# A change to a kernel

A Trainium2 kernel in Tile. Each change is traced through the code before it is run; then its result is given, and at the end why.

## The inputs

The reference program's inputs, by name, type and shape:

~~~text
L0_attn_a_x: float32 [4, 512, 256]
L0_attn_a_qkv_w: float32 [16, 48]
L0_attn_a_conv_w0: float32 [8, 1, 3, 3]
L0_attn_a_conv_b0: float32 [8]
L0_attn_a_conv_w1: float32 [8, 1, 3, 3]
L0_attn_a_conv_b1: float32 [8]
L0_attn_a_proj_w: float32 [16, 16]
L0_attn_a_proj_b: float32 [16]
L0_attn_a_ln_w: float32 [16]
L0_attn_a_ln_b: float32 [16]
L0_attn_b_w_qkv: float32 [768, 256]
L0_attn_b_b_qkv: float32 [768]
L0_ffn_gate_W_packed: int32 [2048, 128]
L0_ffn_gate_scales: float32 [2048, 8]
L0_ffn_up_W_packed: int32 [2048, 128]
L0_ffn_up_scales: float32 [2048, 8]
L0_ffn_down_W_packed: int32 [256, 1024]
L0_ffn_down_scales: float32 [256, 64]
~~~

## The kernel

This version passes the check below. Parts that the changes do not touch are left out, as marked.

~~~python
from contextlib import ExitStack
import numpy as np
import concourse.bass as bass
import concourse.tile as tile
from concourse import mybir
from concourse.masks import make_identity
from concourse._compat import with_exitstack
F32 = mybir.dt.float32
F16 = mybir.dt.float16
I32 = mybir.dt.int32
AF = mybir.ActivationFunctionType
ALU = mybir.AluOpType
AX = mybir.AxisListType
P = 128
B, H, W = 4, 512, 256
C = 16
HEADS, HD = 16, 16
MLP = 2048
NH = MLP // P
EPS = 1e-5
MASK = -1e30
def bcast(ap, axis, n):
    shape = list(ap.shape)
    shape.insert(axis, n)
    return ap.unsqueeze(axis).broadcast_to(shape)
# ... lines 26 to 51 left out
):
    nc = tc.nc
    PE_ONLY = {mybir.EngineType.PE}
    const = ctx.enter_context(tc.tile_pool(name="const", bufs=1, side="left"))
    wpool = ctx.enter_context(tc.tile_pool(name="wffn", bufs=1, side="left"))
    dram = ctx.enter_context(tc.tile_pool(name="dram", bufs=2, space=bass.MemoryType.DRAM))
    side = ctx.enter_context(tc.tile_pool(name="ps2", bufs=2, space=bass.MemoryType.PSUM))
    single = ctx.enter_context(tc.tile_pool(name="ps1", bufs=1, space=bass.MemoryType.PSUM))
    fbank = ctx.enter_context(tc.tile_pool(name="ps3", bufs=3, space=bass.MemoryType.PSUM))
    def pair(name):
        return side.tile([P, 2, 512], F32, tag="pair", name=name)
    def one(name):
        return single.tile([P, 512], F32, tag="one", name=name)
    ident = const.tile([P, P], F32, name="ident")
    make_identity(nc, ident)
    mhalf = const.tile([P, 8], F32, name="mhalf")
    nc.vector.memset(mhalf, -0.5)
    X = [const.tile([P, 4, W], F32, name=f"X{b}") for b in range(B)]
    Wf = {
        name: [[wpool.tile([P, 512], F32, name=f"{name}{par}_{q}") for q in range(4)] for par in range(2)]
        for name in ("g", "u", "d")
    }
    def inv_root(dst, var, scale=1.0):
        n = dst.shape[-1]
        nc.gpsimd.tensor_scalar(dst, var, scale, EPS, ALU.mult, ALU.add)
        nc.gpsimd.tensor_tensor(dst, dst, mhalf[:, 0:n], ALU.pow)
    def newton_root(y, var, t, scale):
        nc.vector.tensor_scalar(var, var, scale, EPS, ALU.mult, ALU.add)
        nc.vector.tensor_scalar(t.bitcast(I32), var.bitcast(I32), 1, None, ALU.logical_shift_right)
        nc.vector.tensor_scalar(y.bitcast(I32), t.bitcast(I32), -1.0, float(0x5F3759DF), ALU.mult, ALU.add)
        for _ in range(3):
            nc.vector.tensor_tensor(t, y, y, ALU.mult)
            nc.vector.scalar_tensor_tensor(t, t, -0.5, var, ALU.mult, ALU.mult)
            nc.vector.scalar_tensor_tensor(y, t, 1.5, y, ALU.add, ALU.mult)
    def window_consts(aw):
        c = {}
        wrep = aw.tile([P, 48], F32, name="wrep")
        nc.scalar.dma_start(out=wrep, in_=qkv_w.unsqueeze(0).broadcast_to([8, C, 48]))
        prep = aw.tile([P, C], F32, name="prep")
        nc.scalar.dma_start(out=prep, in_=proj_w.unsqueeze(0).broadcast_to([8, C, C]))
        sh = aw.tile([P, 3, 8], F32, name="sh")
        nc.scalar.dma_start(out=sh, in_=shift)
        cw = aw.tile([P, 2, 3, 3, 8], F32, name="cw")
        for k, src in enumerate((conv_w0, conv_w1)):
            nc.scalar.dma_start(
                out=cw[:, k].rearrange("p a b c -> p (a b c)"), in_=src.broadcast_to([P, 72])
            )
        lnw = aw.tile([P, C], F32, name="lnw")
        nc.gpsimd.dma_start(out=lnw, in_=ln_w.broadcast_to([P, C]))
        lnb = aw.tile([P, 4], F32, name="lnb")
        for c4 in range(4):
            nc.gpsimd.dma_start(
                out=lnb[32 * c4 : 32 * c4 + 32, :],
                in_=ln_b.rearrange("o (i c) -> o i c", c=4)[:, :, c4].broadcast_to([32, 4]),
            )
        cbcol = aw.tile([C, 1], F32, name="cbcol")
# ... lines 108 to 111 left out
        pbrow = aw.tile([1, C], F32, name="pbrow")
        nc.gpsimd.dma_start(out=pbrow, in_=proj_b)
        ones = aw.tile([C, P], F32, name="ones")
        nc.vector.memset(ones, 1.0)
        halves = aw.tile([P, 64, 2], F32, name="halves")
        iv = ident.rearrange("p (n t) -> p n t", t=2)
        nc.vector.tensor_tensor(halves[:, :, 0], iv[:, :, 0], iv[:, :, 1], ALU.add)
        nc.vector.tensor_scalar(halves[:, :, 0], halves[:, :, 0], 0.5, None, ALU.mult)
        nc.vector.tensor_copy(halves[:, :, 1], halves[:, :, 0])
        c.update(lnw=lnw, lnb=lnb, halves=halves.rearrange("p n t -> p (n t)"))
        yield c
        bw = aw.tile([P, 7, 8, 8], F32, name="bw")
        nc.vector.tensor_tensor(
            bw[:, 0:6],
            bcast(bcast(sh[:, 1, :], 1, 6), 3, 8),
            bcast(wrep.rearrange("p (g d) -> p g d", d=8), 2, 8),
            ALU.mult,
        )
        wc = aw.tile([P, 2, 3, 8], F32, name="wc")
        nc.vector.tensor_tensor(wc[:, 0], cw[:, 0, 1, :, :], bcast(wrep[:, 32:40], 1, 3), ALU.mult)
        nc.vector.tensor_tensor(wc[:, 1], cw[:, 1, :, 1, :], bcast(wrep[:, 40:48], 1, 3), ALU.mult)
        def spread(dst, mask, w8):
            nc.vector.tensor_tensor(dst, bcast(mask, 2, 8), bcast(w8, 1, 8), ALU.mult)
        spread(bw[:, 6], sh[:, 1, :], wc[:, 0, 1, :])
        for t in (0, 2):
            near = aw.tile([P, 8, 8], F32, name=f"near{t}")
            spread(near, sh[:, t, :], wc[:, 0, t, :])
            nc.vector.tensor_tensor(bw[:, 6], bw[:, 6], near, ALU.add)
        taps = aw.tile([P, 3, 8, 8], F32, name="taps")
        for t in range(3):
            spread(taps[:, t], sh[:, 1, :], wc[:, 1, 2 - t, :])
        c.update(bw=bw.rearrange("p g j d -> p (g j d)"), taps=taps.rearrange("p t j d -> p (t j d)"))
        yield c
        pm = aw.tile([P, 1], F32, name="pm")
        nc.vector.tensor_reduce(pm, prep, AX.X, ALU.add)
        nc.vector.tensor_scalar(pm, pm, 1.0 / C, None, ALU.mult)
        nc.vector.tensor_scalar(prep, prep, pm, None, ALU.subtract)
        pw = aw.tile([P, 8, C], F32, name="pw")
        nc.vector.tensor_tensor(pw, bcast(sh[:, 1, :], 2, C), bcast(prep, 1, 8), ALU.mult)
        bm = aw.tile([1, 1], F32, name="bm")
        nc.vector.tensor_reduce(bm, pbrow, AX.X, ALU.add)
        nc.vector.tensor_scalar(bm, bm, 1.0 / C, None, ALU.mult)
        nc.vector.tensor_scalar(pbrow, pbrow, bm, None, ALU.subtract)
        cbm = aw.tile([C, P], F32, name="cbm")
        nc.vector.tensor_scalar(cbm, ones, cbcol, None, ALU.mult)
        ps = one("pbp")
        nc.tensor.matmul(ps[:, 0:C], cbm, prep[0:C, :], start=True, stop=False)
        nc.tensor.matmul(ps[:, 0:C], ones[0:1, :], pbrow, start=False, stop=True)
        pb = aw.tile([P, C], F32, name="pb")
        nc.vector.tensor_copy(pb, ps[:, 0:C])
        c.update(pb=pb, pw=pw.rearrange("p j c -> p (j c)"))
        yield c
    def window_load(a2, b):
        xa = a2.tile([P, 8, P], F32, tag="xa", name=f"xa{b}")
        for s in range(8):
            eng = nc.sync if s % 2 == 0 else nc.scalar
            eng.dma_start(
                out=xa[:, s, :],
                in_=x[b].rearrange("(i s r) (h w) -> s i (r h) w", s=8, r=4, h=2)[s],
            )
        nc.sync.dma_start(out=X[b], in_=x[b].rearrange("(i p) w -> p i w", p=P))
        return xa
    def window_front(a1, a2, c, b, y, state):
        mv = a1.tile([P, 8, 2], F32, tag="mv", name=f"mva{b}")
        for s in range(8):
            st = a2.tile([P, 6], F32, tag="st", name=f"sta{b}_{s}")
            nc.vector.bn_stats(st, y[:, s, :])
            nc.vector.bn_aggr(mv[:, s, :], st)
        yield 3.5
        ps = one(f"pm{b}")
        mm = ps[:, 0:16].rearrange("p (s t) -> p s t", t=2)
        nc.tensor.matmul(ps[:, 0:16], c["halves"], mv.rearrange("p s t -> p (s t)"), start=True, stop=True)
        mean = a1.tile([P, 8], F32, tag="mean", name=f"mean{b}")
        nc.vector.tensor_scalar(mean, mm[:, :, 0], -1.0, None, ALU.mult)
        off = a1.tile([P, 8], F32, tag="off", name=f"off{b}")
        nc.vector.tensor_tensor(off, mv[:, :, 0], mean, ALU.add)
        nc.vector.tensor_tensor(off, off, off, ALU.mult)
        nc.vector.tensor_tensor(off, off, mm[:, :, 1], ALU.add)
        rs = a1.tile([P, 8], F32, tag="rs", name=f"rsa{b}")
        inv_root(rs, off)
        nc.gpsimd.tensor_tensor(mean, mean, rs, ALU.mult)
        for s in range(8):
            nc.scalar.activation(
                y[:, s, :], y[:, s, :], AF.Identity, bias=mean[:, s : s + 1], scale=rs[:, s : s + 1]
            )
        yield 5.5
        ps = pair(f"yTp{b}")
        for s in range(8):
            nc.tensor.transpose(ps[:, s // 4, (s % 4) * P : (s % 4 + 1) * P], y[:, s, :], ident)
        yT = a1.tile([P, 8, P], F32, tag="yT", name=f"yT{b}")
        nc.scalar.copy(yT.rearrange("p s q -> p (s q)"), ps.rearrange("p a q -> p (a q)"))
        yield 1.5
        T = a2.tile([P, 8, 8, 8, 8], F32, tag="T", name=f"T{b}")
        lp = one(f"lepe{b}")
        for u in range(4):
            ps = pair(f"qkv{b}_{u}")
            for a in range(2):
                s = 2 * u + a
                nc.tensor.matmul(ps[:, a, 0:448], yT[:, s, :], c["bw"], start=True, stop=True)
                t0, t1 = (1 if s == 0 else 0), (2 if s == 7 else 3)
                nc.tensor.matmul(
                    lp[:, (s - 1 + t0) * 64 : (s - 1 + t1) * 64],
                    yT[:, s, :],
                    c["taps"][:, t0 * 64 : t1 * 64],
                    start=s == 0,
                    stop=s == 7,
                    skip_group_check=True,
                )
            nc.scalar.copy(
                T[:, 0:7, 2 * u : 2 * u + 2].rearrange("p g a j d -> p g a (j d)"),
                ps[:, :, 0:448].rearrange("p a (g e) -> p g a e", g=7),
            )
            yield 0.5
        nc.scalar.copy(T[:, 7].rearrange("p s j d -> p (s j d)"), lp)
        state[b] = (y, T)
    def window_middle(a1, a2, c, b, state, fill=iter(())):
        y, T = state[b]
        att = a1.tile([P, 8, 8, C], F32, tag="att", name=f"att{b}")
        state[b] = (y, att)
        scale = 8.0 ** -0.5
        for br in (1, 0):
            def win(g):
                return T[:, g] if br == 0 else T[:, g].rearrange("p s j d -> p j s d")
            qv, kv, vv, lv = win(br), win(2 + br), win(4 + br), win(6 + br)
            av = (att if br == 0 else att.rearrange("p s j c -> p j s c"))[:, :, :, 8 * br : 8 * br + 8]
            sc = a1.tile([P, 64, 8], F32, tag="sc", name=f"sc{b}_{br}")
            for hf in range(2):
                tmp = a2.tile([P, 4, 8, 8, 8], F32, tag="tmp", name=f"tq{b}_{br}_{hf}")
                for k4 in range(4):
                    nc.vector.tensor_tensor(tmp[:, k4], qv, bcast(kv[:, :, 4 * hf + k4, :], 2, 8), ALU.mult)
                nc.vector.tensor_reduce(
                    sc[:, :, 4 * hf : 4 * hf + 4].rearrange("p w k -> p k w"),
                    tmp.rearrange("p k w q d -> p k (w q) d"),
                    AX.X,
                    ALU.add,
                )
                yield 4.9
            mx = a1.tile([P, 64], F32, tag="mx", name=f"mx{b}_{br}")
            nc.vector.tensor_reduce(mx, sc, AX.X, ALU.max)
            nc.vector.tensor_tensor(sc, sc, bcast(mx, 2, 8), ALU.subtract)
            nc.scalar.activation(sc, sc, AF.Exp, scale=scale)
            next(fill, None)
            sm = a1.tile([P, 64], F32, tag="sm", name=f"sm{b}_{br}")
            nc.vector.tensor_reduce(sm, sc, AX.X, ALU.add)
            nc.vector.reciprocal(sm, sm)
            nc.vector.tensor_tensor(sc, sc, bcast(sm, 2, 8), ALU.mult)
            yield 4.5
            scq = sc.rearrange("p (w q) k -> p w q k", w=8)
            for hf in range(2):
                ws = slice(4 * hf, 4 * hf + 4)
                tmp = a2.tile([P, 8, 4, 8, 8], F32, tag="tmp", name=f"tv{b}_{br}_{hf}")
                for k in range(8):
                    nc.vector.tensor_tensor(
                        tmp[:, k], bcast(scq[:, ws, :, k], 3, 8), bcast(vv[:, ws, k, :], 2, 8), ALU.mult
                    )
                nc.vector.tensor_tensor(tmp[:, 0:4], tmp[:, 0:4], tmp[:, 4:8], ALU.add)
                nc.vector.tensor_tensor(tmp[:, 0:2], tmp[:, 0:2], tmp[:, 2:4], ALU.add)
                nc.vector.tensor_tensor(tmp[:, 0], tmp[:, 0], tmp[:, 1], ALU.add)
                nc.vector.tensor_tensor(av[:, ws], tmp[:, 0], lv[:, ws], ALU.add)
                yield 5.3
    def window_back(a1, a2, c, b, state, hf):
        y, att = state[b]
        s4 = slice(4 * hf, 4 * hf + 4)
        attf = att.rearrange("p s j c -> p s (j c)")
        n = f"{b}_{hf}"
        if hf == 0:
            state[b, "zx"] = a1.tile([P, 4, W], F32, tag="zx", name=f"zx{b}")
        zx = state[b, "zx"]
        pss = pair(f"aTp{n}")
        ps = pss[:, 0, :]
        for s in range(4):
            nc.tensor.transpose(ps[:, s * P : (s + 1) * P], attf[:, 4 * hf + s], ident)
        aT = a1.tile([P, 4, P], F32, tag="aT", name=f"aT{n}")
        nc.scalar.copy(aT.rearrange("p s q -> p (s q)"), ps)
        yield 1.0
        ps = pss[:, 1, :]
        for s in range(4):
            nc.tensor.matmul(ps[:, s * P : (s + 1) * P], aT[:, s, :], c["pw"], start=True, stop=True)
        pr = a1.tile([P, 32, C], F32, tag="pr", name=f"pr{n}")
        nc.vector.tensor_tensor(pr, ps.rearrange("p (n c) -> p n c", c=C), bcast(c["pb"], 1, 32), ALU.add)
        sq = a2.tile([P, 32, C], F32, tag="sq", name=f"sqa{n}")
        nc.scalar.activation(sq, pr, AF.Square)
        ss = a2.tile([P, 32], F32, tag="ss", name=f"ss{n}")
        nc.vector.tensor_reduce(ss, sq, AX.X, ALU.add)
        root = a2.tile([P, 2, 32], F32, tag="root", name=f"root{n}")
        newton_root(root[:, 0], ss, root[:, 1], 1.0 / C)
        nc.vector.tensor_tensor(pr, pr, bcast(root[:, 0], 2, C), ALU.mult)
        nc.vector.tensor_tensor(pr, pr, bcast(c["lnw"], 1, 32), ALU.mult)
        z = a2.tile([P, 8, 4, C], F32, tag="sq", name=f"z{n}")
        nc.vector.tensor_tensor(
            z.rearrange("p j s c -> p s j c"),
            pr.rearrange("p (s j) c -> p s j c", s=4),
            y[:, s4].rearrange("p s (j c) -> p s j c", c=C),
            ALU.add,
        )
        yield 7.5
        ps = pair(f"zT{n}")
        for j in range(8):
            nc.tensor.transpose(
                ps[0:64, j // 4, (j % 4) * P : (j % 4 + 1) * P], z[:, j].rearrange("p s c -> p (s c)"), ident
            )
        zs = a2.tile([64, P, 8], F32, tag="zs", name=f"zs{n}")
        for k, copy in ((0, nc.scalar.copy), (1, nc.vector.tensor_copy)):
            copy(
                zs[:, :, 4 * k : 4 * k + 4].rearrange("q p j -> q j p"),
                ps[0:64, k, :].rearrange("q (j p) -> q j p", p=P),
            )
        for s in range(4):
            for cg in range(4):
                q = s * C + 4 * cg
                (nc.sync if cg % 2 == 0 else nc.scalar).dma_start(
                    out=zx[hf::2, cg, 64 * s : 64 * s + 64],
                    in_=zs[q : q + 4].rearrange("q (i e) j -> q i (e j)", i=16),
                )
        if hf == 1:
            yield 4.5
            for i in range(4):
                nc.vector.scalar_tensor_tensor(
                    X[b][:, i, :], zx[:, i, :], c["lnb"][:, i : i + 1], X[b][:, i, :], ALU.add, ALU.add
                )
            yield 0.0
        else:
            yield 1.5
    def dequant(take, temp):
        mats = {"g": (gate_p, gate_s), "u": (up_p, up_s), "d": (down_p, down_s)}
        for at, n in enumerate(("g0", "u0", "g1", "u1", "d0", "d1", "g2", "u2", "g3", "u3", "d2", "d3")):
            name, q = n[0], int(n[1])
            src, scl = mats[name]
            cols = slice(q * 512, (q + 1) * 512)
            pk = take(I32, f"pk{n}", at < 6, 0)
            nc.sync.dma_start(out=pk, in_=src[:, cols])
            sb = take(F32, f"sb{n}", at < 6, 1)
            for k in range(8):
                eng = nc.sync if k % 2 == 0 else nc.scalar
                eng.dma_start(out=sb[16 * k : 16 * k + 16, :], in_=scl[k : k + 1, cols].broadcast_to([16, 512]))
            w = temp.tile([P, 512], I32, tag="dw", name=f"dw{n}")
            nc.vector.tensor_scalar(w, pk, 12, 0x000F0000, ALU.logical_shift_left, ALU.bitwise_and)
            nc.vector.scalar_tensor_tensor(w, pk, 15, w, ALU.bitwise_and, ALU.bitwise_or)
            v = pk
            nc.vector.scalar_tensor_tensor(v, w, 3, w, ALU.logical_shift_left, ALU.bitwise_or)
            nc.vector.tensor_scalar(
                v, v, 9, 0x8E008E00 - (1 << 32), ALU.logical_shift_left, ALU.bitwise_and
            )
            halves16 = v.bitcast(F16).rearrange("p (n t) -> p n t", t=2)
            for par in range(2):
                nc.vector.scalar_tensor_tensor(
                    Wf[name][par][q], halves16[:, :, par], 16384.0, sb, ALU.mult, ALU.mult
                )
            yield 2.9
    def norm_rows(pool, b, name, out, first=4.5):
        xb = X[b]
        mv = pool.tile([P, 4, 2], F32, tag="mv", name=f"mv_{name}")
        for i in range(4):
            st = pool.tile([P, 6], F32, tag="st", name=f"st_{name}_{i}")
            nc.vector.bn_stats(st, xb[:, i, :])
            nc.vector.bn_aggr(mv[:, i, :], st)
        rs = pool.tile([P, 4], F32, tag="rs", name=f"rs_{name}")
        inv_root(rs, mv[:, :, 1])
        xT = pool.tile([P, 2, 512], F32, tag="xT", name=f"xT_{name}", bufs=3)
        ps = pair(f"xTp_{name}")
        for i in range(4):
            xn = pool.tile([P, 2, P], F32, tag="xn", name=f"xn_{name}_{i}")
            nc.vector.tensor_scalar(
                xn,
                xb[:, i, :].rearrange("p (j par) -> p par j", par=2),
                mv[:, i, 0:1],
                rs[:, i : i + 1],
                ALU.subtract,
                ALU.mult,
            )
            yield first if i == 0 else 0.6
            for par in range(2):
                nc.tensor.transpose(ps[:, par, i * P : (i + 1) * P], xn[:, par, :], ident)
        nc.scalar.copy(xT, ps)
        out.append(xT)
        yield 1.3
    def ffn(pool, ipool, b, xT, name, tanh, last):
        for half in range(2):
            inter = []
            for n in range(8 * half, 8 * half + 8):
                q, o = n // 4, (n % 4) * P
                pg = fbank.tile([P, 512], F32, tag="ps", name=f"pg_{name}_{n}")
                for par in range(2):
                    nc.tensor.matmul(
                        pg, Wf["g"][par][q][:, o : o + P], xT[:, par, :], start=par == 0, stop=par == 1
                    )
                gs = pool.tile([P, 512], F32, tag="gs", name=f"gs_{name}_{n}")
                if tanh:
                    nc.scalar.copy(gs, pg)
                    g2 = pool.tile([P, 512], F32, tag="g2", name=f"g2_{name}_{n}")
                    nc.scalar.activation(g2, gs, AF.Square, scale=0.044715 ** 0.5)
                    nc.vector.scalar_tensor_tensor(g2, g2, 1.0, gs, ALU.add, ALU.mult)
                    nc.scalar.activation(g2, g2, AF.Tanh, scale=0.7978845608028654)
                else:
                    nc.scalar.activation(gs, pg, AF.Gelu_apprx_tanh)
                yield
                pu = fbank.tile([P, 512], F32, tag="ps", name=f"pu_{name}_{n}")
                for par in range(2):
                    nc.tensor.matmul(
                        pu, Wf["u"][par][q][:, o : o + P], xT[:, par, :], start=par == 0, stop=par == 1
                    )
                it = ipool.tile([P, 512], F32, tag="it", name=f"it_{name}_{n}")
                if tanh:
                    gu = pool.tile([P, 512], F32, tag="gu", name=f"gu_{name}_{n}")
                    nc.vector.scalar_tensor_tensor(gu, pu, 0.5, gs, ALU.mult, ALU.mult)
                    nc.vector.scalar_tensor_tensor(it, g2, 1.0, gu, ALU.add, ALU.mult)
                else:
                    nc.vector.tensor_tensor(it, pu, gs, ALU.mult)
                inter.append(it)
                yield
            for i in range(4):
                po = fbank.tile([P, 512], F32, tag="ps", name=f"po_{name}_{half}_{i}")
                for k in range(8):
                    n = 8 * half + k
                    j, par = n // 2, n % 2
                    nc.tensor.matmul(
                        po[:, 0:W],
                        inter[k][:, i * P : (i + 1) * P],
                        Wf["d"][par][j // 2][:, (j % 2) * W : (j % 2 + 1) * W],
                        start=k == 0,
                        stop=k == 7,
                    )
                    if k % 4 == 3:
                        yield
                nc.vector.tensor_tensor(X[b][:, i, :], po[:, 0:W], X[b][:, i, :], ALU.add)
                if last and half == 1:
                    nc.sync.dma_start(out=out[b, i * P : (i + 1) * P, :], in_=X[b][:, i, :])
    def causal_consts(bc, c):
        wqk_t = bc.tile([P, 2, 2, HEADS, HD], F32, name="wqk_t")
        wv_t = bc.tile([P, 2, 256], F32, name="wv_t")
        nc.sync.dma_start(out=wv_t, in_=wv)
        bv_t = bc.tile([P, 256], F32, name="bv_t")
        nc.scalar.dma_start(out=bv_t, in_=bv.broadcast_to([P, 256]))
        bias_t = bc.tile([P, 512], F32, name="bias_t")
        rt = bc.tile([P, 4, 4, 32], F32, name="rt")
        mask = bc.tile([P, 512], F32, name="mask")
# ... lines 448 to 452 left out
        sq = bc.tile([P, 4, HEADS, 32], F32, name="sq")
        nc.vector.memset(sq, 0.0)
        sk = [bc.tile([P, HEADS, 32], F32, name=f"sk{i}") for i in range(2)]
# ... lines 456 to 458 left out
        V = bc.tile([P, 4, HEADS, 32], F32, name="V")
        nc.vector.memset(V, 0.0)
        nc.vector.memset(V[:, :, :, HD : HD + 1], 1.0)
        with tc.tile_pool(name="prep", bufs=1, side="left") as prep_pool:
            rows = prep_pool.tile([32, 4, 512], F32, name="rope_rows")
            nc.sync.dma_start(out=rows, in_=rope[0:32])
            brow = prep_pool.tile([1, 2, HEADS, HD], F32, name="brow")
# ... lines 466 to 472 left out
            for kind in range(2):
                w = prep_pool.tile([P, 2, HEADS, 32], F32, name=f"wraw{kind}")
# ... lines 475 to 478 left out
            one_row = prep_pool.tile([1, P], F32, name="one_row")
# ... lines 480 to 496 left out
        c.update(wqk=wqk_t, wv=wv_t, bv=bv_t, bias=bias_t, rt=rt, mask=mask, sq=sq, sk=sk, V=V)
    def causal_attention(b1, b2, b4, c, b, xT):
        sq, sk, v, rt = c["sq"], c["sk"], c["V"], c["rt"]
        qT = b1.tile([P, 4, 512], F32, tag="qT", name=f"qT{b}")
        kT = b1.tile([P, 4, 512], F32, tag="kT", name=f"kT{b}")
        def project(i):
            ps = pair(f"qkv_b{b}_{i}")
            rows = slice(i * P, (i + 1) * P)
            for par in range(2):
                nc.tensor.matmul(
                    ps[:, 0, :], xT[:, par, rows], c["wqk"][:, :, par], start=par == 0, stop=par == 1
                )
            for par in range(2):
                nc.tensor.matmul(
                    ps[:, 1, 0:256], xT[:, par, rows], c["wv"][:, par, :], start=par == 0, stop=par == 1
                )
            qb = b2.tile([P, 2, HEADS, HD], F32, tag="qb", name=f"qb{b}_{i}")
            nc.vector.tensor_tensor(qb.rearrange("p k h d -> p (k h d)"), ps[:, 0, :], c["bias"], ALU.add)
            nc.vector.tensor_tensor(
                v[:, i, :, 0:HD],
                ps[:, 1, 0:256].rearrange("p (h d) -> p h d", d=HD),
                c["bv"].rearrange("p (h d) -> p h d", d=HD),
                ALU.add,
            )
            for kind, dst in ((0, sq[:, i]), (1, sk[i % 2])):
                cos, sin = rt[:, 2 * kind, i, 0:HD], rt[:, 2 * kind + 1, i, 0:HD]
                turned = b4.tile([P, HEADS, 2, 8], F32, tag="turned", name=f"turned{b}_{i}_{kind}")
                for half in range(2):
                    nc.gpsimd.tensor_tensor(
                        turned[:, :, half],
                        qb[:, kind, :, 8 - 8 * half : 16 - 8 * half],
                        bcast(sin[:, 8 * half : 8 * half + 8], 1, HEADS),
                        ALU.mult,
                    )
                straight = b2.tile([P, HEADS, HD], F32, tag="straight", name=f"straight{b}_{i}_{kind}")
                nc.vector.tensor_tensor(straight, qb[:, kind], bcast(cos, 1, HEADS), ALU.mult)
                nc.vector.tensor_tensor(
                    dst[:, :, 0:HD], straight, turned.rearrange("p h a d -> p h (a d)"), ALU.add
                )
        def turn(i):
            rows = slice(i * P, (i + 1) * P)
            ps = pair(f"qkT{b}_{i}")
            for kind, src in ((0, sq[:, i]), (1, sk[i % 2])):
                flat = src.rearrange("p h d -> p (h d)")
                for g in range(4):
                    nc.tensor.transpose(ps[:, kind, g * P : (g + 1) * P], flat[:, g * P : (g + 1) * P], ident)
            nc.scalar.copy(qT[:, :, rows], ps[:, 0, :].rearrange("p (g q) -> p g q", g=4))
            nc.scalar.copy(kT[:, :, rows], ps[:, 1, :].rearrange("p (g q) -> p g q", g=4))
# ... lines 545 to 552 left out
        def maxima(g, tiles):
# ... lines 554 to 569 left out
            for hl in range(4):
                for i, at, n in places:
                    h = 4 * g + hl
                    junk = b2.tile([P, 512], F32, tag="junk", name=f"junk{b}_{i}_{h}")
# ... lines 574 to 591 left out
        def weights(g, tiles):
# ... lines 593 to 606 left out
            for k in range(2):
                e = b4.tile([P, 2, 512], F32, tag="e", name=f"e{b}_{g}_{tiles[0]}_{k}")
# ... lines 609 to 620 left out
        def values(g, tiles):
            if tiles[0] == 0:
                outs[g] = one(f"o{b}_{g}")
            for kt in tiles:
                n = 512 - kt * P
                for hl in range(4):
                    h0 = 32 * hl
                    e, at = es[g, kt, hl // 2]
                    nc.tensor.matmul(
                        outs[g][h0 : h0 + 32, kt * P : 512],
                        v[:, kt, 4 * g + hl, :],
                        e[:, hl % 2, at : at + n],
                        start=kt == 0,
                        stop=kt == 3,
                    )
            if tiles[-1] == 3:
                oT = b2.tile([P, 512], F32, tag="oT", name=f"oT{b}_{g}")
                nc.vector.tensor_copy(oT, outs[g])
                outs[g] = oT
        def finish(g):
# ... lines 641 to 644 left out
            inv = b2.tile([P, 4, 4], F32, tag="inv", name=f"inv{b}_{g}")
            nc.vector.reciprocal(inv, got[:, :, :, HD])
            o = b2.tile([P, 4, 4, HD], F32, tag="o", name=f"on{b}_{g}")
# ... lines 648 to 673 left out
    def weave(main, work, share):
        with tc.manual_schedule(engines=PE_ONLY):
            owed = 0.0
            for w in work:
                owed += w * share
                while owed >= 1.72:
                    owed -= 1.72
                    next(main, None)
            for _ in main:
                pass
    def last_on(engine):
        return next(i for i in reversed(nc.cur_bb.bb.instructions) if i.engine == engine)
    def drain(work):
        for _ in work:
            pass
    def along(work, other):
        for w in work:
            yield w + next(other, 0.0)
        for w in other:
            yield w
    def between(work, other):
        for w in work:
            yield w
            next(other, None)
        yield from other
    got, state = [], {}
    with ExitStack() as left:
        aw = left.enter_context(tc.tile_pool(name="aw", bufs=1, side="left"))
        a1 = left.enter_context(tc.tile_pool(name="a1", bufs=1, side="left"))
        a2 = left.enter_context(tc.tile_pool(name="a2", bufs=2, side="left"))
        f1 = ctx.enter_context(tc.tile_pool(name="f1", bufs=2, side="right"))
        i1 = ctx.enter_context(tc.tile_pool(name="i1", bufs=10, side="right"))
        def take(dt, name, early, k):
            pool, tag = (i1, "it") if early else (f1, ("g2", "gu")[k])
            return pool.tile([P, 512], dt, tag=tag, name=name)
        xa = window_load(a2, 0)
        made = window_consts(aw)
        words = dequant(take, a1)
        with tc.manual_schedule(engines={mybir.EngineType.PE, mybir.EngineType.DVE}):
            wconst = next(made)
            front = window_front(a1, a2, wconst, 0, xa, state)
            next(front)
            next(front)
            next(made)
            next(words)
            next(words)
            next(front)
            next(words)
            next(words)
            drain(front)
            y1 = window_load(a2, 1)
            middle = window_middle(a1, a2, wconst, 0, state, words)
            next(middle)
            next(made)
            for _ in range(8):
                next(middle)
            backs = [window_back(a1, a2, wconst, 0, state, hf) for hf in range(2)]
            next(backs[0])
            next(middle)
            next(backs[0])
            next(backs[1])
            next(backs[0])
            next(backs[1])
            front = window_front(a1, a2, wconst, 1, y1, state)
            next(backs[1])
            next(front)
            for step in backs + [middle]:
                drain(step)
            drain(norm_rows(f1, 0, "f0", got))
        for eng in (mybir.EngineType.DVE, mybir.EngineType.SP, mybir.EngineType.Activation):
            left.enter_context(tc.issue_after(last_on(eng)))
        def beside_window(b):
            middle = window_middle(a1, a2, wconst, b, state)
            if b == 1:
                yield from front
                middle = along(middle, words)
            other = iter(())
            if b + 1 < B:
                other = window_front(a1, a2, wconst, b + 1, window_load(a2, b + 1), state)
            yield from between(middle, other)
            for hf in range(2):
                yield from window_back(a1, a2, wconst, b, state, hf)
            yield from norm_rows(f1, b, f"f{b}", got)
        for b in range(3):
            weave(ffn(f1, i1, b, got[b], f"f{b}", False, False), beside_window(b + 1), 0.8 if b == 0 else 1.0)
    bc = ctx.enter_context(tc.tile_pool(name="bc", bufs=1, side="left"))
    cc, got2, mine, mem = {}, [], [], {}
    def beside_causal(b):
        if b == 0:
            yield from causal_consts(bc, cc)
            mem["b1"] = ctx.enter_context(tc.tile_pool(name="b1", bufs=1, side="left"))
            mem["b2"] = ctx.enter_context(tc.tile_pool(name="b2", bufs=2, side="left"))
            mem["b4"] = ctx.enter_context(tc.tile_pool(name="b4", bufs=4, side="left"))
            yield from norm_rows(f1, b, f"b{b}", mine)
        yield from causal_attention(mem["b1"], mem["b2"], mem["b4"], cc, b, mine[b])
        yield from norm_rows(f1, b, f"s{b}", got2)
        if b + 1 < B:
            yield from norm_rows(f1, b + 1, f"b{b + 1}", mine, 0.6)
    weave(ffn(f1, i1, 3, got[3], "f3", True, False), beside_causal(0), 0.85)
    for b in range(3):
        weave(ffn(f1, i1, b, got2[b], f"s{b}", True, True), beside_causal(b + 1), 0.9)
    weave(ffn(f1, i1, 3, got2[3], "s3", False, True), iter(()), 1.0)
def _constants():
    p = np.arange(P)[:, None, None] // C
    t = np.arange(3)[None, :, None]
    j = np.arange(8)[None, None, :]
    shift = (p == j + t - 1).astype(np.float32)
    inv = (1.0 / 10000.0 ** (np.arange(0, HD, 2, dtype=np.float32) / np.float32(HD))).astype(np.float32)
# ... lines 782 to 785 left out
    for half, sign in ((0, -1.0), (1, 1.0)):
# ... lines 787 to 792 left out
def _lay_out(inp):
# ... lines 794 to 797 left out
    turn = np.r_[8:16, 0:8]
# ... lines 799 to 809 left out
    def hidden(a):
        return asc(a.reshape(8, P, 2, -1).transpose(3, 0, 2, 1).reshape(-1, MLP))
    conv_b = np.concatenate([np.tile(got["attn_a_conv_b0"], 8), np.tile(got["attn_a_conv_b1"], 8)])
# ... lines 813 to 833 left out
def kernel(**inputs):
# ... lines 835 to 842 left out
    for name, a in laid.items():
        arrays[f"in_{name}_dram"] = a
        args.append(nc.dram_tensor(f"in_{name}_dram", a.shape, _mybir.dt.from_np(a.dtype), kind="ExternalInput").ap())
    args.append(nc.dram_tensor("out_0_dram", (B, H, W), _mybir.dt.float32, kind="ExternalOutput").ap())
# ... lines 847 to 851 left out
~~~

## The check

Each version is built for the chip and then run in the instruction-level simulator with its race detector on. The run must end, and the outputs must be finite and agree with the reference within bounds. A version can fail by a data race, a semaphore race, a deadlock, NaN or inf, wrong values, a read of memory that it has not written, or a refusal by the build. The simulator fills memory that was never written with NaN and refuses most reads of bytes that still belong to an earlier tile. Tile gives a tile its slot at its first write; tiles of one tag take their slots in the order in which the code first writes them, while other ready work may be reordered; a deadlock over slots is found when the kernel is built.

## Change 1, to the kernel above

~~~diff
--- before.py
+++ after.py
@@ -118,7 +118,7 @@
         nc.vector.tensor_tensor(halves[:, :, 0], iv[:, :, 0], iv[:, :, 1], ALU.add)
         nc.vector.tensor_scalar(halves[:, :, 0], halves[:, :, 0], 0.5, None, ALU.mult)
         nc.vector.tensor_copy(halves[:, :, 1], halves[:, :, 0])
-        c.update(lnw=lnw, lnb=lnb, halves=halves.rearrange("p n t -> p (n t)"))
+        c.update(lnb=lnb, halves=halves.rearrange("p n t -> p (n t)"))
         yield c
         bw = aw.tile([P, 7, 8, 8], F32, name="bw")
         nc.vector.tensor_tensor(
@@ -147,7 +147,12 @@
         nc.vector.tensor_scalar(pm, pm, 1.0 / C, None, ALU.mult)
         nc.vector.tensor_scalar(prep, prep, pm, None, ALU.subtract)
         pw = aw.tile([P, 8, C], F32, name="pw")
-        nc.vector.tensor_tensor(pw, bcast(sh[:, 1, :], 2, C), bcast(prep, 1, 8), ALU.mult)
+        nc.vector.tensor_tensor(
+            pw.rearrange("p j (c i) -> p j c i", c=4),
+            bcast(bcast(sh[:, 1, :], 2, 4), 3, 4),
+            bcast(prep.rearrange("p (i c) -> p c i", c=4), 1, 8),
+            ALU.mult,
+        )
         bm = aw.tile([1, 1], F32, name="bm")
         nc.vector.tensor_reduce(bm, pbrow, AX.X, ALU.add)
         nc.vector.tensor_scalar(bm, bm, 1.0 / C, None, ALU.mult)
@@ -158,19 +163,21 @@
         nc.tensor.matmul(ps[:, 0:C], cbm, prep[0:C, :], start=True, stop=False)
         nc.tensor.matmul(ps[:, 0:C], ones[0:1, :], pbrow, start=False, stop=True)
         pb = aw.tile([P, C], F32, name="pb")
-        nc.vector.tensor_copy(pb, ps[:, 0:C])
-        c.update(pb=pb, pw=pw.rearrange("p j c -> p (j c)"))
+        nc.vector.tensor_copy(pb.rearrange("p (c i) -> p c i", c=4), ps[:, 0:C].rearrange("p (i c) -> p c i", c=4))
+        lnp = aw.tile([P, C], F32, name="lnp")
+        nc.vector.tensor_copy(lnp.rearrange("p (c i) -> p c i", c=4), lnw.rearrange("p (i c) -> p c i", c=4))
+        c.update(lnw=lnp, pb=pb, pw=pw.rearrange("p j c -> p (j c)"))
         yield c
-    def window_load(a2, b):
+    def window_load(a2, b, eng=None):
         xa = a2.tile([P, 8, P], F32, tag="xa", name=f"xa{b}")
         for s in range(8):
-            eng = nc.sync if s % 2 == 0 else nc.scalar
-            eng.dma_start(
+            (nc.sync if s % 2 == 0 else eng or nc.sync).dma_start(
                 out=xa[:, s, :],
                 in_=x[b].rearrange("(i s r) (h w) -> s i (r h) w", s=8, r=4, h=2)[s],
             )
+        return xa
+    def rows_load(b):
         nc.sync.dma_start(out=X[b], in_=x[b].rearrange("(i p) w -> p i w", p=P))
-        return xa
     def window_front(a1, a2, c, b, y, state):
         mv = a1.tile([P, 8, 2], F32, tag="mv", name=f"mva{b}")
         for s in range(8):
@@ -224,114 +231,160 @@
             yield 0.5
         nc.scalar.copy(T[:, 7].rearrange("p s j d -> p (s j d)"), lp)
         state[b] = (y, T)
-    def window_middle(a1, a2, c, b, state, fill=iter(())):
+    def window_middle(a1, a2, c, b, state):
         y, T = state[b]
         att = a1.tile([P, 8, 8, C], F32, tag="att", name=f"att{b}")
         state[b] = (y, att)
         scale = 8.0 ** -0.5
-        for br in (1, 0):
-            def win(g):
-                return T[:, g] if br == 0 else T[:, g].rearrange("p s j d -> p j s d")
-            qv, kv, vv, lv = win(br), win(2 + br), win(4 + br), win(6 + br)
-            av = (att if br == 0 else att.rearrange("p s j c -> p j s c"))[:, :, :, 8 * br : 8 * br + 8]
-            sc = a1.tile([P, 64, 8], F32, tag="sc", name=f"sc{b}_{br}")
+        def half(hf):
+            return slice(4 * hf, 4 * hf + 4)
+        def flat(t):
+            return t.rearrange("p a b c -> p (a b c)")
+        def scores(br):
+            sc = a1.tile([P, 8, 8, 8], F32, tag="sc", name=f"sc{b}_{br}")
             for hf in range(2):
-                tmp = a2.tile([P, 4, 8, 8, 8], F32, tag="tmp", name=f"tq{b}_{br}_{hf}")
-                for k4 in range(4):
-                    nc.vector.tensor_tensor(tmp[:, k4], qv, bcast(kv[:, :, 4 * hf + k4, :], 2, 8), ALU.mult)
+                tmp = a1.tile([P, 4, 8, 64], F32, tag="tmp", name=f"tq{b}_{br}_{hf}")
+                if br == 0:
+                    nc.vector.tensor_tensor(
+                        tmp.rearrange("p w k (q d) -> p (w k) q d", d=8),
+                        bcast(T[:, 0, half(hf)].rearrange("p w q d -> p w (q d)"), 2, 8).rearrange(
+                            "p w k (q d) -> p w k q d", d=8),
+                        bcast(T[:, 2, half(hf)].rearrange("p w k d -> p (w k) d"), 2, 8),
+                        ALU.mult,
+                    )
+                else:
+                    nc.vector.tensor_tensor(
+                        tmp,
+                        bcast(flat(T[:, 1]), 1, 4),
+                        bcast(T[:, 3, half(hf)].rearrange("p k j d -> p k (j d)"), 2, 8),
+                        ALU.mult,
+                    )
+                dst = sc[:, half(hf)].rearrange("p w q k -> p w k q") if br == 0 else (
+                    sc[:, :, :, half(hf)].rearrange("p s j k -> p k s j"))
                 nc.vector.tensor_reduce(
-                    sc[:, :, 4 * hf : 4 * hf + 4].rearrange("p w k -> p k w"),
-                    tmp.rearrange("p k w q d -> p k (w q) d"),
-                    AX.X,
+                    dst, tmp.rearrange("p a b (c d) -> p a b c d", d=8), AX.X, ALU.add
+                )
+                yield 4.6
+            mx = a1.tile([P, 64], F32, tag="mx", name=f"mx{b}_{br}")
+            sk = sc.rearrange("p s j k -> p (s j) k")
+            nc.vector.tensor_reduce(mx, sk, AX.X, ALU.max)
+            nc.vector.tensor_tensor(sk, sk, bcast(mx, 2, 8), ALU.subtract)
+            order = "p s j k -> p s k j" if br == 0 else "p s j k -> p k s j"
+            e = a2.tile([P, 8, 8, 8], F32, tag="ek", name=f"ek{b}_{br}")
+            nc.scalar.activation(e, sc.rearrange(order), AF.Exp, scale=scale)
+            state[b, br] = e
+            yield 1.4
+        def values(br):
+            e = state[b, br]
+            sm = a1.tile([P, 8, 8], F32, tag="sm", name=f"sm{b}_{br}")
+            order = "p s k j -> p s j k" if br == 0 else "p k s j -> p s j k"
+            nc.vector.tensor_reduce(sm, e.rearrange(order), AX.X, ALU.add)
+            smf = sm.rearrange("p s j -> p (s j)")
+            nc.vector.reciprocal(smf, smf)
+            nc.vector.tensor_tensor(e, e, bcast(sm, 2, 8) if br == 0 else bcast(sm, 1, 8), ALU.mult)
+            yield 2.3
+            for hf in range(2):
+                tmp = a1.tile([P, 4, 8, 64] if br == 0 else [P, 8, 4, 64], F32, tag="tmp", name=f"tv{b}_{br}_{hf}")
+                if br == 0:
+                    nc.vector.tensor_tensor(
+                        tmp.rearrange("p w k (q d) -> p (w k) q d", d=8),
+                        bcast(flat(e[:, half(hf)]), 2, 8).rearrange("p (n q) d -> p n q d", q=8),
+                        bcast(T[:, 4, half(hf)].rearrange("p w k d -> p (w k) d"), 2, 8),
+                        ALU.mult,
+                    )
+                    part = lambda k: tmp[:, :, k]
+                else:
+                    nc.vector.tensor_tensor(
+                        tmp.rearrange("p k s (j d) -> p k (s j) d", d=8),
+                        bcast(e[:, :, half(hf)].rearrange("p k s j -> p k (s j)"), 3, 8),
+                        bcast(T[:, 5].rearrange("p k j d -> p k (j d)"), 2, 4).rearrange(
+                            "p k s (j d) -> p k s j d", d=8),
+                        ALU.mult,
+                    )
+                    part = lambda k: tmp[:, k]
+                for n in (4, 2, 1):
+                    nc.vector.tensor_tensor(part(slice(0, n)), part(slice(0, n)), part(slice(n, 2 * n)), ALU.add)
+                nc.vector.tensor_tensor(
+                    att[:, half(hf), :, 8 * br : 8 * br + 8],
+                    part(0).rearrange("p s (j d) -> p s j d", d=8),
+                    T[:, 6 + br, half(hf)],
                     ALU.add,
                 )
-                yield 4.9
-            mx = a1.tile([P, 64], F32, tag="mx", name=f"mx{b}_{br}")
-            nc.vector.tensor_reduce(mx, sc, AX.X, ALU.max)
-            nc.vector.tensor_tensor(sc, sc, bcast(mx, 2, 8), ALU.subtract)
-            nc.scalar.activation(sc, sc, AF.Exp, scale=scale)
-            next(fill, None)
-            sm = a1.tile([P, 64], F32, tag="sm", name=f"sm{b}_{br}")
-            nc.vector.tensor_reduce(sm, sc, AX.X, ALU.add)
-            nc.vector.reciprocal(sm, sm)
-            nc.vector.tensor_tensor(sc, sc, bcast(sm, 2, 8), ALU.mult)
-            yield 4.5
-            scq = sc.rearrange("p (w q) k -> p w q k", w=8)
+                yield 5.1
+        yield from scores(0)
+        yield from scores(1)
+        yield from values(0)
+        yield from values(1)
+    def window_back(a1, a2, c, b, state):
+        y, att = state[b]
+        attf = att.rearrange("p s j c -> p s (j c)")
+        zx = a1.tile([P, 4, W], F32, tag="zx", name=f"zx{b}")
+        ss = a1.tile([P, 2, 32], F32, tag="ss", name=f"ss{b}")
+        prs = {}
+        def project(hf):
+            n = f"{b}_{hf}"
+            pss = pair(f"aTp{n}")
+            ps = pss[:, 0, :]
+            for s in range(4):
+                nc.tensor.transpose(ps[:, s * P : (s + 1) * P], attf[:, 4 * hf + s], ident)
+            aT = a1.tile([P, 4, P], F32, tag="aT", name=f"aT{n}")
+            nc.scalar.copy(aT.rearrange("p s q -> p (s q)"), ps)
+            yield 1.2
+            ps = pss[:, 1, :]
+            for s in range(4):
+                nc.tensor.matmul(ps[:, s * P : (s + 1) * P], aT[:, s, :], c["pw"], start=True, stop=True)
+            yield 0.0
+            pr = prs[hf] = a2.tile([P, 32, C], F32, tag="pr", name=f"pr{n}")
+            nc.vector.tensor_tensor(pr, ps.rearrange("p (n c) -> p n c", c=C), bcast(c["pb"], 1, 32), ALU.add)
+            sq = a2.tile([P, 32, C], F32, tag="sq", name=f"sqa{n}")
+            nc.scalar.activation(sq, pr, AF.Square)
+            nc.vector.tensor_tensor(pr, pr, bcast(c["lnw"], 1, 32), ALU.mult)
+            nc.vector.tensor_reduce(ss[:, hf], sq, AX.X, ALU.add)
+            yield 1.8
+        def turn():
+            root = a1.tile([P, 2, 64], F32, tag="root", name=f"root{b}")
+            newton_root(root[:, 0], ss.rearrange("p a n -> p (a n)"), root[:, 1], 1.0 / C)
+            zs = []
             for hf in range(2):
-                ws = slice(4 * hf, 4 * hf + 4)
-                tmp = a2.tile([P, 8, 4, 8, 8], F32, tag="tmp", name=f"tv{b}_{br}_{hf}")
-                for k in range(8):
-                    nc.vector.tensor_tensor(
-                        tmp[:, k], bcast(scq[:, ws, :, k], 3, 8), bcast(vv[:, ws, k, :], 2, 8), ALU.mult
-                    )
-                nc.vector.tensor_tensor(tmp[:, 0:4], tmp[:, 0:4], tmp[:, 4:8], ALU.add)
-                nc.vector.tensor_tensor(tmp[:, 0:2], tmp[:, 0:2], tmp[:, 2:4], ALU.add)
-                nc.vector.tensor_tensor(tmp[:, 0], tmp[:, 0], tmp[:, 1], ALU.add)
-                nc.vector.tensor_tensor(av[:, ws], tmp[:, 0], lv[:, ws], ALU.add)
-                yield 5.3
-    def window_back(a1, a2, c, b, state, hf):
-        y, att = state[b]
-        s4 = slice(4 * hf, 4 * hf + 4)
-        attf = att.rearrange("p s j c -> p s (j c)")
-        n = f"{b}_{hf}"
-        if hf == 0:
-            state[b, "zx"] = a1.tile([P, 4, W], F32, tag="zx", name=f"zx{b}")
-        zx = state[b, "zx"]
-        pss = pair(f"aTp{n}")
-        ps = pss[:, 0, :]
-        for s in range(4):
-            nc.tensor.transpose(ps[:, s * P : (s + 1) * P], attf[:, 4 * hf + s], ident)
-        aT = a1.tile([P, 4, P], F32, tag="aT", name=f"aT{n}")
-        nc.scalar.copy(aT.rearrange("p s q -> p (s q)"), ps)
-        yield 1.0
-        ps = pss[:, 1, :]
-        for s in range(4):
-            nc.tensor.matmul(ps[:, s * P : (s + 1) * P], aT[:, s, :], c["pw"], start=True, stop=True)
-        pr = a1.tile([P, 32, C], F32, tag="pr", name=f"pr{n}")
-        nc.vector.tensor_tensor(pr, ps.rearrange("p (n c) -> p n c", c=C), bcast(c["pb"], 1, 32), ALU.add)
-        sq = a2.tile([P, 32, C], F32, tag="sq", name=f"sqa{n}")
-        nc.scalar.activation(sq, pr, AF.Square)
-        ss = a2.tile([P, 32], F32, tag="ss", name=f"ss{n}")
-        nc.vector.tensor_reduce(ss, sq, AX.X, ALU.add)
-        root = a2.tile([P, 2, 32], F32, tag="root", name=f"root{n}")
-        newton_root(root[:, 0], ss, root[:, 1], 1.0 / C)
-        nc.vector.tensor_tensor(pr, pr, bcast(root[:, 0], 2, C), ALU.mult)
-        nc.vector.tensor_tensor(pr, pr, bcast(c["lnw"], 1, 32), ALU.mult)
-        z = a2.tile([P, 8, 4, C], F32, tag="sq", name=f"z{n}")
-        nc.vector.tensor_tensor(
-            z.rearrange("p j s c -> p s j c"),
-            pr.rearrange("p (s j) c -> p s j c", s=4),
-            y[:, s4].rearrange("p s (j c) -> p s j c", c=C),
-            ALU.add,
-        )
-        yield 7.5
-        ps = pair(f"zT{n}")
-        for j in range(8):
-            nc.tensor.transpose(
-                ps[0:64, j // 4, (j % 4) * P : (j % 4 + 1) * P], z[:, j].rearrange("p s c -> p (s c)"), ident
-            )
-        zs = a2.tile([64, P, 8], F32, tag="zs", name=f"zs{n}")
-        for k, copy in ((0, nc.scalar.copy), (1, nc.vector.tensor_copy)):
-            copy(
-                zs[:, :, 4 * k : 4 * k + 4].rearrange("q p j -> q j p"),
-                ps[0:64, k, :].rearrange("q (j p) -> q j p", p=P),
-            )
-        for s in range(4):
-            for cg in range(4):
-                q = s * C + 4 * cg
-                (nc.sync if cg % 2 == 0 else nc.scalar).dma_start(
-                    out=zx[hf::2, cg, 64 * s : 64 * s + 64],
-                    in_=zs[q : q + 4].rearrange("q (i e) j -> q i (e j)", i=16),
-                )
-        if hf == 1:
-            yield 4.5
+                pr = prs[hf]
+                nc.vector.tensor_tensor(pr, pr, bcast(root[:, 0, 32 * hf : 32 * hf + 32], 2, C), ALU.mult)
+                z = a2.tile([P, 8, C, 4], F32, tag="sq", name=f"z{b}_{hf}")
+                nc.vector.tensor_tensor(
+                    z.rearrange("p j (c i) s -> p s j c i", c=4),
+                    pr.rearrange("p (s j) (c i) -> p s j c i", s=4, c=4),
+                    y[:, 4 * hf : 4 * hf + 4].rearrange("p s (j i c) -> p s j c i", j=8, c=4),
+                    ALU.add,
+                )
+                zs.append(z)
+            state[b, "z"] = zs
+            yield 5.0
+        def move(hf):
+            n = f"{b}_{hf}"
+            z = state[b, "z"][hf]
+            ps = pair(f"zT{n}")
+            for j in range(8):
+                nc.tensor.transpose(
+                    ps[0:64, j // 4, (j % 4) * P : (j % 4 + 1) * P],
+                    z[:, j].rearrange("p c s -> p (c s)"),
+                    ident,
+                )
+            zs = a2.tile([64, P, 8], F32, tag="zs", name=f"zs{n}")
+            at = ps[0:64].rearrange("q a (j p) -> q (a j) p", p=P)
+            for k, copy in ((0, nc.scalar.copy), (1, nc.vector.tensor_copy)):
+                copy(zs[:, 64 * k : 64 * k + 64, :].rearrange("q p j -> q j p"), at[:, :, 64 * k : 64 * k + 64])
+            zd = dram.tile([4, 16, 16, 64], F32, tag="zd", name=f"zd{n}")
+            nc.sync.dma_start(out=zd.rearrange("c m n e -> (c m) (n e)"), in_=zs.rearrange("q p j -> q (p j)"))
+            for c4 in range(4):
+                nc.sync.dma_start(
+                    out=zx[32 * c4 + hf : 32 * c4 + 32 : 2].rearrange("n i (s e) -> n (i s) e", s=4),
+                    in_=zd[c4].rearrange("m n e -> n m e"),
+                )
+        def add():
             for i in range(4):
                 nc.vector.scalar_tensor_tensor(
                     X[b][:, i, :], zx[:, i, :], c["lnb"][:, i : i + 1], X[b][:, i, :], ALU.add, ALU.add
                 )
-            yield 0.0
-        else:
-            yield 1.5
+        return project, turn, move, add
     def dequant(take, temp):
         mats = {"g": (gate_p, gate_s), "u": (up_p, up_s), "d": (down_p, down_s)}
         for at, n in enumerate(("g0", "u0", "g1", "u1", "d0", "d1", "g2", "u2", "g3", "u3", "d2", "d3")):
@@ -341,9 +394,7 @@
             pk = take(I32, f"pk{n}", at < 6, 0)
             nc.sync.dma_start(out=pk, in_=src[:, cols])
             sb = take(F32, f"sb{n}", at < 6, 1)
-            for k in range(8):
-                eng = nc.sync if k % 2 == 0 else nc.scalar
-                eng.dma_start(out=sb[16 * k : 16 * k + 16, :], in_=scl[k : k + 1, cols].broadcast_to([16, 512]))
+            nc.sync.dma_start(out=sb, in_=scl[:, cols].unsqueeze(1).broadcast_to([8, 16, 512]))
             w = temp.tile([P, 512], I32, tag="dw", name=f"dw{n}")
             nc.vector.tensor_scalar(w, pk, 12, 0x000F0000, ALU.logical_shift_left, ALU.bitwise_and)
             nc.vector.scalar_tensor_tensor(w, pk, 15, w, ALU.bitwise_and, ALU.bitwise_or)
@@ -706,7 +757,7 @@
         def take(dt, name, early, k):
             pool, tag = (i1, "it") if early else (f1, ("g2", "gu")[k])
             return pool.tile([P, 512], dt, tag=tag, name=name)
-        xa = window_load(a2, 0)
+        xa = window_load(a2, 0, nc.scalar)
         made = window_consts(aw)
         words = dequant(take, a1)
         with tc.manual_schedule(engines={mybir.EngineType.PE, mybir.EngineType.DVE}):
@@ -719,40 +770,52 @@
             next(words)
             next(front)
             next(words)
-            next(words)
+            rows_load(0)
             drain(front)
             y1 = window_load(a2, 1)
-            middle = window_middle(a1, a2, wconst, 0, state, words)
+            rows_load(1)
+            middle = window_middle(a1, a2, wconst, 0, state)
             next(middle)
             next(made)
-            for _ in range(8):
+            for _ in range(10):
                 next(middle)
-            backs = [window_back(a1, a2, wconst, 0, state, hf) for hf in range(2)]
-            next(backs[0])
+            project, turn, move, add = window_back(a1, a2, wconst, 0, state)
+            first, second = project(0), project(1)
+            next(first)
             next(middle)
-            next(backs[0])
-            next(backs[1])
-            next(backs[0])
-            next(backs[1])
-            front = window_front(a1, a2, wconst, 1, y1, state)
-            next(backs[1])
-            next(front)
-            for step in backs + [middle]:
-                drain(step)
+            next(first)
+            next(second)
+            next(first)
+            next(second)
+            next(second)
+            drain(turn())
+            move(0)
+            move(1)
+            next(words)
+            add()
             drain(norm_rows(f1, 0, "f0", got))
+            drain(middle)
         for eng in (mybir.EngineType.DVE, mybir.EngineType.SP, mybir.EngineType.Activation):
             left.enter_context(tc.issue_after(last_on(eng)))
         def beside_window(b):
             middle = window_middle(a1, a2, wconst, b, state)
             if b == 1:
-                yield from front
+                yield from window_front(a1, a2, wconst, 1, y1, state)
                 middle = along(middle, words)
             other = iter(())
             if b + 1 < B:
                 other = window_front(a1, a2, wconst, b + 1, window_load(a2, b + 1), state)
+                rows_load(b + 1)
             yield from between(middle, other)
+            project, turn, move, add = window_back(a1, a2, wconst, b, state)
             for hf in range(2):
-                yield from window_back(a1, a2, wconst, b, state, hf)
+                yield from project(hf)
+            yield from turn()
+            for hf in range(2):
+                move(hf)
+                yield 1.5
+            yield 6.0
+            add()
             yield from norm_rows(f1, b, f"f{b}", got)
         for b in range(3):
             weave(ffn(f1, i1, b, got[b], f"f{b}", False, False), beside_window(b + 1), 0.8 if b == 0 else 1.0)
~~~

### Trace

1. Hunks in order.
- `window_consts`: `lnw` leaves the first `c.update`. `pw`, `pb` and a new `lnp` take channel order (c i) instead of (i c).
- `window_load`: odd slices go to `eng or nc.sync`. The X load moves to `rows_load`.
- `window_middle`: split into `scores` and `values`. `tmp` moves to a1 with one buffer, and a new `ek` tag appears in a2.
- `window_back`: returns four closures. `z` becomes [P,8,C,4], the `zs` copies split differently over PSUM, and data passes through a DRAM tile `zd`.
- `dequant`: one DMA loads `sb`.
- Driver: three words, then a fourth after `move(1)`. Front 1 moves wholly into the weave.

2. Moved constants. Is `lnw` missing when read? `c` is one dictionary, and `next(made)` for the third part runs right after the first `next(middle)`, long before `project` reads `c["lnw"]`. `lnp` is written in all 16 columns through `p (c i) -> p c i`, and `pb` likewise. For `pw` the operands are [P,8,4,4] on each side, and out (c,i) takes prep column 4i+c. The mean over channels and the RMS are order-free. Closed.

3. Loads. `rows_load(0)` and `rows_load(1)` precede `add()` for those batches. In the weave, `rows_load(b + 1)` covers X[2] and X[3]. xa2 takes xa0's slot; its last reader is the `z` add in `turn()`, traced earlier. Nothing is read unwritten.

4. Scores, br 0. `tmp[w,k,(q d)]` takes T0[w,q,d] times T2[w,k,d]. The reduce over d gives [w,k,q], written into `sc` viewed as w k q, so sc[s,j,k] is right. For br 1, tmp[k,s,(j d)] is T1[s,j,d]·T3[k,j,d]; half 0 fills k 0..3, half 1 fills 4..7. The max and subtraction run over k. Exp stores br 0 as [s,k,j] and br 1 as [k,s,j]. The values agree with the old window views.

5. Are the operands legal? In br 0 the first input is [P,4,8,8,8] against an output [P,32,8,8]. The input's strides are w 64, k 0, (q d) contiguous, which is three free dimensions once merged. The output is contiguous, and the other input is (w k) 8, q 0, d 1. The Trainium skill calls the tensor-tensor layout three 3-D patterns; each operand fits when merged. The `z` add is named with four free dimensions. Its output strides are s 1, j 64, c 16, i 4, so c and i merge. Input y has s 128, j 16, so s and j merge, then c 1, i 4. `pr` is contiguous. Each is three or fewer, with 2048/4 = 512 elements on every side. Whether the builder merges for itself is not shown; this stays a small open risk.

6. Values. `sm` reduces over k in both layouts, and `bcast(sm, 2, 8)` matches [s,k,j] while `bcast(sm, 1, 8)` matches [k,s,j]. br 0: tmp[w,k,(q d)] = e[w,k,q]·V[w,k,d]. br 1: tmp[k,s,(j d)] = e[k,s,j]·V[k,j,d]. The folds for n = 4, 2, 1 use disjoint halves along k; `part(0)` is [P,4,64], and `att[:, half(hf)]` receives s rows. The two `ek` buffers hold br 0 and br 1 together; the next batch's first one waits for `values(0)`, traced earlier. One `sc` buffer suffices because scores(1) writes after Exp(0) is traced.

7. Does `project(0)` read `att` too early? The middle has 12 yields: 3 per scores, 3 per values. One plus ten nexts reach the 11th, after values(1) half 0. So att s 0..3 is complete for both branches. The 12th next precedes `second`, which reads s 4..7. Each `project` has three yields, and the driver calls each three times, so both halves of `ss` and both `pr` are traced before `turn()`.

8. Slots in the back part. Tag `sq` (two): sqa0, sqa1, z0, z1; z0 waits for the reduce of sqa0, earlier in DVE order. `pair` (two): aTp0, aTp1, zT0, zT1; zT0 waits for the `pr` add of half 0, also earlier. `aT` has one buffer, and half 0's matmuls precede half 1's copy in trace. No cycle here.

9. `move`: ScalarE copies p 0..63 and VectorE p 64..127, each over both banks of `ps`. Formerly each had its own bank. Can the two readers collide? The Trainium skill says even read against read in one bank and quadrant raises an error. Tile, however, serializes any same-bank pair from two engines within one tensor, and `ps` is one tile. Thus the copies follow one another; this costs time only.

10. Is the round trip correct? Row q = (4c+i)·4+s, so m = 4i+s within c. Column p·8+j gives n = p//8 and e = (p%8)·8+j. Destination partition is 32c+hf+2n, free index 256i+64s+e. The old code wrote partition hf+2(16c+n), row cg = i, columns 64s+e. Same place. For c4 = 3, hf = 1 the slice runs 97..127 by 2, 16 partitions. The DRAM write and reads share the tracked tile `zd`, so the reads wait for its completion; queue order is not relied on. Both hf fill all of `zx` before `add()`.

11. Scales: `scl[:, cols]` as [8,16,512] puts row k on partitions 16k..16k+15, as the eight DMAs did.

12. Are weights traced before the FFN reads them? Words 1 to 4 (g0 u0 g1 u1) precede the weave, enough for n = 0..7. Front 1 yields 12.5; times 0.8 over 1.72 gives 5 FFN steps. Then d0 comes with the first middle step (9 steps done after it), d1 with the second (12). Down weights are read first at step 17. g2 and u2 are traced by step 18, while half 1 starts at step 25. d3, the eighth, is traced before step 30, and d2/d3 are read from step 41. Closed.

13. Tag `it` now interleaves: 8 word tiles, it0–it1, d0's two, it2–it3, d1's two, it4–it5, it6–it7. Ten slots. Does it6 wait on it0, which lives until `po`? With a fixed rotation the 19th tile would land on the 9th's slot, and that would lock. Tile, though, allocates from a free pool; d0's and d1's four slots free after their dequantisation on DVE, which depends on no later FFN step. Six FFN tiles plus those freed slots leave room for it6 and it7. This is the closest call in the driver.

14. SBUF: `tmp` drops 8 KiB, `ek` adds 4 KiB, `pr` adds 2 KiB; other growth is below 1 KiB. No growth overall.

15. Weighing: no certain fault emerged. The riskiest new access is the two-engine read of both PSUM banks in `move`, closed by Tile's same-bank ordering on `ps`. The residual doubts are the unmerged 5-D operand names and the interleaved `it` slots. The forecast is that the version passes.

Verdict before the run: it passes the check (chance of passing: 77 in 100).

### Result

The version passed the check.

## Why change 1 passed

A near version produced NaN or inf:

~~~text
NonfiniteError: aTp0_0_369 has 32768 nan elements, 50%
~~~

From that version to this one:

~~~diff
--- before.py
+++ after.py
@@ -778,5 +778,5 @@
             next(middle)
             next(made)
-            for _ in range(9):
+            for _ in range(10):
                 next(middle)
             project, turn, move, add = window_back(a1, a2, wconst, 0, state)
~~~

The easiest place to break is the hand-counted advance of `middle` before `project(0)` reads `att`. `window_middle` yields 12 times: three in each `scores`, three in each `values`. One `next(middle)` plus `for _ in range(10):` makes 11, so the generator stops at the yield after half 0 of `values(1)`. By then `att[:, half(hf), :, 8 * br : 8 * br + 8]` has been written for s 0..3 in both branches, all that `attf[:, 4 * hf + s]` reads for hf 0. The twelfth call comes before `second` first reads s 4..7.

The near version had `range(9)`, hence 10 calls. The tenth yield is the 2.3 one in `values(1)`, after `e` is scaled but before any branch 1 row enters `att`. `project(0)` then transposes 16-channel groups whose upper 8 were unwritten. Of the 128 transposed rows (j c), 64 are NaN, over 512 columns: 64 × 512 = 32768, half of the 128 × 512 elements that the transposes write in `aTp0_0`, which gives the message's count and its 50%. The deciding rule comes from the code and the check: a read traced before its write has no writer to wait for, and the simulator fills memory that was never written with NaN, which these transposes moved into `aTp0_0`.

The trace in hindsight. The forecast was right. Step 7 decided it: 12 yields, an 11th that completes s 0..3 for both branches, a 12th before `second`. The near run confirms that count, failing at one call fewer. The recounts of steps 10, 12, 13 and 14 agree with the code: partition 32c+hf+2n, 5 FFN steps before d0, the 19th `it` tile being it6, and 8 KiB saved against 4 and 2 added. The pass settles for the build and simulator step 5's doubt about operand dimensions, step 9's shared banks in `move` and step 13's slots; it settles nothing about the chip. Step 5 left the builder's merging of dimensions open, and step 13 leaned on a free pool rather than a fixed rotation.

To carry over. When a generator's stages are reordered and a driver advances it by a fixed number of `next` calls, recount the yields and list which slices are written at the stop before a consumer is traced, for every branch that fills them.
